# Transformer layer with relative-bias attention and parallel sign-weight feed-forward

A Trainium2 kernel in raw Bass, and a series of changes to it. Each change is traced through the code, then its result is given.

Sixteen chunks of 512 tokens are normalised, transposed and multiplied by the query, key, value and sign-weight feed-forward matrices; the queries and keys are split into three BF16 parts and stored in `parts_dram`, and the feed-forward result plus `x` goes to `base_dram`. Then 64 heads run: the stacked parts are loaded into `q_stack` and `k_stack`, a first pass over the scores finds each query's maximum, and a second pass forms exponentials and multiplies them by `v_ones`, whose columns of ones give the softmax denominator. A last loop projects the attention result and adds the stored base. The five engines each run their own instruction stream, and named semaphores with explicit counts order every hand-over between them. The loops over chunks and heads are `Fori` loops with separately written first or last passes, and `at_least` drops a wait whose value is a Python integer of zero or less.

## The inputs

The reference program's inputs, by name, type and shape:

~~~text
L0_attn_x: float32 [4, 2048, 256]
L0_attn_Wq: float32 [256, 256]
L0_attn_bq: float32 [256]
L0_attn_Wk: float32 [256, 256]
L0_attn_bk: float32 [256]
L0_attn_Wv: float32 [256, 256]
L0_attn_bv: float32 [256]
L0_attn_Wp: float32 [256, 256]
L0_attn_bp: float32 [256]
L0_attn_bias_table: float32 [499, 16]
L0_attn_temperature: float32 [1]
L0_ffn_w1: float32 [1024, 256]
L0_ffn_b1: float32 [1024]
L0_ffn_w2: float32 [256, 1024]
L0_ffn_b2: float32 [256]
~~~

## The kernel

This version passes the check below.

~~~python
from contextlib import ExitStack
import concourse.bass as bass
from concourse import mybir
ALU = mybir.AluOpType
ACT = mybir.ActivationFunctionType
AX = mybir.AxisListType
F32 = mybir.dt.float32
BF16 = mybir.dt.bfloat16
P = 128
BATCH, TOKENS, EMB = 4, 2048, 256
HEADS = 16
HDIM = EMB // HEADS
HIDDEN = 1024
TABLE = 499
EPS = 1e-5
KT = EMB // P
HT = HIDDEN // P
CHUNK = 512
TPC = CHUNK // P
CHUNKS = BATCH * TOKENS // CHUNK
CPB = TOKENS // CHUNK
NHEAD = BATCH * HEADS
QT = TOKENS // P
PARTS = 3
PAIRS = 6
SROWS = PAIRS * HDIM
MROWS = SROWS + PARTS
SLOTS = 3
VCOLS = 32
STEPS = QT
UNITS = 4
AHEAD = 4
FIRST_KEY = TOKENS - CHUNK
WWIDE = CHUNK + 3 * P
REV = CHUNK + P - 2
DELTA = 1024
ITEMS = 2 * KT
def at_least(engine, sem, value):
    if isinstance(value, int) and value <= 0:
        return
    engine.wait_ge(sem, value)
def build(nc, x, wq, bq, wk, bk, wv, bv, wp, bp, table, temperature, w1, b1, w2, b2, out):
    with ExitStack() as ctx:
        def sb(name, shape, dt=F32):
            return ctx.enter_context(nc.sbuf_tensor(name, shape, dt))
        def sem(name):
            return ctx.enter_context(nc.semaphore(name))
        parts_dram = nc.dram_tensor("parts_dram", [2, PARTS, BATCH * EMB, TOKENS], BF16).ap()
        base_dram = nc.dram_tensor("base_dram", [BATCH * TOKENS, EMB], F32).ap()
        delta_dram = nc.dram_tensor("delta_dram", [2, HEADS, DELTA], F32).ap()
        ident = sb("ident", [P, P])
        ident16 = sb("ident16", [P, P], BF16)
        scale = sb("scale", [P, 1])
        wproj = sb("wproj", [P, KT, EMB])
        vo = sb("vo", [P, NHEAD, QT, HDIM])
        wq_sb = sb("wq_sb", [P, KT, EMB])
        wk_sb = sb("wk_sb", [P, KT, EMB])
        wv_sb = sb("wv_sb", [P, KT, EMB])
        sign1 = sb("sign1", [P, KT, HIDDEN], BF16)
        sign2 = sb("sign2", [P, HT, EMB])
        alpha1 = sb("alpha1", [P, HT])
        alpha2 = sb("alpha2", [P, KT])
        alpha2_row = sb("alpha2_row", [P, EMB])
        bq_col = sb("bq_col", [P, KT])
        bk_col = sb("bk_col", [P, KT])
        b1_col = sb("b1_col", [P, HT])
        bv_row = sb("bv_row", [P, EMB])
        b2_row = sb("b2_row", [P, EMB])
        bp_row = sb("bp_row", [P, EMB])
        x_in = sb("x_in", [P, 2, TPC, EMB])
        stats = sb("stats", [P, TPC, 6])
        wait_here = sb("wait_here", [P, 1])
        moments = sb("moments", [P, TPC, 2])
        std = sb("std", [P, TPC])
        rstd = sb("rstd", [P, TPC])
        eps_col = sb("eps_col", [P, 1])
        xn = sb("xn", [P, TPC, EMB])
        xt = sb("xt", [P, KT, CHUNK])
        xt_rest = sb("xt_rest", [P, KT, CHUNK])
        xt_parts = sb("xt_parts", [P, PARTS, KT, CHUNK], BF16)
        hid = sb("hid", [P, HT, CHUNK])
        qk_val = sb("qk_val", [P, 2, CHUNK])
        qk_rest = sb("qk_rest", [P, 2, CHUNK])
        qk_part = sb("qk_part", [P, 2, PARTS, CHUNK], BF16)
        base = sb("base", [P, TPC, EMB])
        stack_room = sb("stack_room", [P, 2, SLOTS, TOKENS], BF16)
        q_stack = stack_room[:, 0]
        k_stack = stack_room[:, 1]
        exps = sb("exps", [P, 2, TOKENS])
        v_ones = sb("v_ones", [P, QT, VCOLS])
        bias_max = sb("bias_max", [P, WWIDE])
        bias_exp = sb("bias_exp", [P, CHUNK])
        peaks = sb("peaks", [P, QT, UNITS])
        peak = sb("peak", [P, QT])
        zeros = sb("zeros", [P, QT])
        neg_peak = sb("neg_peak", [P, 2, QT])
        peak_parts = sb("peak_parts", [P, P // QT, QT], BF16)
        peak_rows = sb("peak_rows", [PARTS * QT, P], BF16)
        att_t = sb("att_t", [P, CHUNK])
        rden = sb("rden", [P, TPC, CPB])
        w1_raw = exps[:, 0].rearrange("p (t c) -> p t c", t=HT)
        w2_raw = exps[:, 1].rearrange("p (t c) -> p t c", t=KT)
        sgn_pos = hid[:, 0:4].rearrange("p a b -> p (a b)")
        sgn_neg = hid[:, 4:8].rearrange("p a b -> p (a b)")
        table_in = qk_val[:, 0, 0:4 * HEADS].rearrange("p (t h) -> p t h", t=4)
        table_t = xn[0:HEADS].rearrange("p a b -> p (a b)")
        delta = xt_rest[0:HEADS].rearrange("p a b -> p (a b)")
        delta_rev = qk_rest[0:HEADS].rearrange("p a b -> p (a b)")
        diag = base[:, 0:KT, 0:P]
        all_ones = base[:, KT, 0:P]
        o_in = xn
        o_t = xt
        base_in = x_in
        ps = ctx.enter_context(nc.psum_tensor("ps", [P, 8, CHUNK], F32))
        w_loaded = sem("w_loaded")
        consts = sem("consts")
        ident_ok = sem("ident_ok")
        setup_step = sem("setup_step")
        signs_ok = sem("signs_ok")
        alpha2_turned = sem("alpha2_turned")
        sign_turned = sem("sign_turned")
        sign_copied = sem("sign_copied")
        table_turned = sem("table_turned")
        delta_ok = sem("delta_ok")
        delta_stored = sem("delta_stored")
        x_loaded = sem("x_loaded")
        ln_step = sem("ln_step")
        var_ok = sem("var_ok")
        std_ok = sem("std_ok")
        xn_ok = sem("xn_ok")
        xt_turned = sem("xt_turned")
        xt_ok = sem("xt_ok")
        xt_step = sem("xt_step")
        xt_parts_ok = sem("xt_parts_ok")
        qkv_ready = sem("qkv_ready")
        qkv_taken = sem("qkv_taken")
        h_ready = sem("h_ready")
        h_taken = sem("h_taken")
        y_ready = sem("y_ready")
        y_taken = [sem("y_taken0"), sem("y_taken1")]
        split_step = sem("split_step")
        split_ok = sem("split_ok")
        base_step = sem("base_step")
        base_ok = sem("base_ok")
        base_stored = sem("base_stored")
        part_stored = [sem("part_stored0"), sem("part_stored1")]
        stack_loaded = sem("stack_loaded")
        bias_max_loaded = sem("bias_max_loaded")
        bias_exp_loaded = sem("bias_exp_loaded")
        ones_ok = sem("ones_ok")
        unit_ready = sem("unit_ready")
        unit_done = sem("unit_done")
        peak_ok = sem("peak_ok")
        peak_step = sem("peak_step")
        peak_split = sem("peak_split")
        peak_turned = sem("peak_turned")
        peak_copied = sem("peak_copied")
        peak_loaded = sem("peak_loaded")
        scores_ready = [sem("scores_ready0"), sem("scores_ready1")]
        scores_biased = sem("scores_biased")
        exp_done = [sem("exp_done0"), sem("exp_done1")]
        v_copied = sem("v_copied")
        pv_done = sem("pv_done")
        att_copied = sem("att_copied")
        att_turned = sem("att_turned")
        rden_ok = sem("rden_ok")
        att_ok = sem("att_ok")
        base_loaded = [sem("base_loaded0"), sem("base_loaded1")]
        o_copied = sem("o_copied")
        o_turned = sem("o_turned")
        ot_ok = [sem("ot_ok0"), sem("ot_ok1")]
        proj_ready = sem("proj_ready")
        out_ok = sem("out_ok")
        out_stored = [sem("out_stored0"), sem("out_stored1")]
        x_rows = x.rearrange("b (g t p) c -> p (b g) t c", t=TPC, p=P)
        out_rows = out.rearrange("b (g t p) c -> p (b g) t c", t=TPC, p=P)
        base_rows = base_dram.rearrange("(g t p) c -> p g t c", t=TPC, p=P)
        LOADS = 15
        TURNS = 2 * HT * KT
        block = ctx.enter_context(nc.Block())
        @block.sync
        def _(sp):
            def row(v):
                return bass.AP(tensor=v.tensor, offset=v.offset, ap=[[0, P], [1, v.shape[0]]])
            def weight(w):
                return w.rearrange("(t p) c -> p t c", p=P)
            sp.dma_start(x_in[:, 0], x_rows[:, 0]).then_inc(x_loaded, 16)
            sp.dma_start(w1_raw, w1.rearrange("(t p) c -> p t c", p=P)).then_inc(w_loaded, 16)
            sp.dma_start(w2_raw, w2.rearrange("(t p) c -> p t c", p=P)).then_inc(w_loaded, 16)
            sp.dma_start(table_in[:, 0:3], table[0:3 * P, :].rearrange("(t p) h -> p t h", p=P)).then_inc(w_loaded, 16)
            sp.dma_start(table_in[0:TABLE - 3 * P, 3], table[3 * P:TABLE, :]).then_inc(w_loaded, 16)
            sp.dma_start(scale[:, :], row(temperature)).then_inc(w_loaded, 16)
            sp.dma_start(b1_col[:, :], b1.rearrange("(t p) -> p t", p=P),
                         allow_slow_non_contiguous=True).then_inc(w_loaded, 16)
            sp.dma_start(bq_col[:, :], bq.rearrange("(t p) -> p t", p=P),
                         allow_slow_non_contiguous=True).then_inc(w_loaded, 16)
            sp.dma_start(bk_col[:, :], bk.rearrange("(t p) -> p t", p=P),
                         allow_slow_non_contiguous=True).then_inc(w_loaded, 16)
            sp.dma_start(bv_row[:, :], row(bv)).then_inc(w_loaded, 16)
            sp.dma_start(b2_row[:, :], row(b2)).then_inc(w_loaded, 16)
            sp.dma_start(bp_row[:, :], row(bp)).then_inc(w_loaded, 16)
            sp.dma_start(wq_sb[:], weight(wq)).then_inc(w_loaded, 16)
            sp.dma_start(wk_sb[:], weight(wk)).then_inc(w_loaded, 16)
            sp.dma_start(wv_sb[:], weight(wv)).then_inc(w_loaded, 16)
            sp.dma_start(wproj[:], weight(wp)).then_inc(w_loaded, 16)
            sp.wait_ge(delta_ok, 1)
            sp.dma_start(delta_dram[0], delta).then_inc(delta_stored, 16)
            sp.dma_start(delta_dram[1], delta_rev).then_inc(delta_stored, 16)
            sp.wait_ge(delta_stored, 32)
            def load_x(c):
                sp.dma_start(x_in[:, bass.ds(c % 2, 1)], x_rows[:, bass.ds(c, 1)]).then_inc(x_loaded, 16)
            def store_parts(c):
                rows = (c // CPB) * EMB
                cols = (c % CPB) * CHUNK
                for i in range(ITEMS):
                    sp.wait_ge(split_ok, ITEMS * c + i + 1)
                    dst = parts_dram[i // KT, :, bass.ds(rows + (i % KT) * P, P), bass.ds(cols, CHUNK)]
                    sp.dma_start(dst.rearrange("a r c -> r a c"), qk_part[:, i % 2]).then_inc(part_stored[i % 2], 16)
            def store_base(c):
                sp.wait_ge(base_ok, c + 1)
                sp.dma_start(base_rows[:, bass.ds(c, 1)], base[:]).then_inc(base_stored, 16)
            load_x(1)
            store_parts(0)
            with sp.Fori(1, CHUNKS - 1) as c:
                store_base(c - 1)
                load_x(c + 1)
                store_parts(c)
            store_base(CHUNKS - 2)
            store_parts(CHUNKS - 1)
            store_base(CHUNKS - 1)
            for i in range(2):
                sp.wait_ge(part_stored[i], 16 * 2 * CHUNKS)
            sp.wait_ge(base_stored, 16 * CHUNKS)
            def load_stack(n):
                slot = n % SLOTS
                at_least(sp, stack_loaded, 16 * 12 * n)
                at = 0
                for a in range(PARTS):
                    k = PARTS - a
                    for j in range(k):
                        sp.dma_start(q_stack[at + j * HDIM:at + (j + 1) * HDIM, bass.ds(slot, 1), :],
                                     parts_dram[0, a, bass.ds(n * HDIM, HDIM), :]).then_inc(stack_loaded, 16)
                    for j in range(k):
                        sp.dma_start(k_stack[at + j * HDIM:at + (j + 1) * HDIM, bass.ds(slot, 1), :],
                                     parts_dram[1, j, bass.ds(n * HDIM, HDIM), :]).then_inc(stack_loaded, 16)
                    at += k * HDIM
            def toeplitz(which, n, width):
                r = delta_dram[which, bass.ds(n % HEADS, 1), 0:width]
                return bass.AP(tensor=r.tensor, offset=r.offset, ap=[[1, P], [1, width]])
            def load_bias_max(n):
                if not isinstance(n, int) or n > 0:
                    sp.wait_ge(unit_done, 64 * (n - 1) + 16)
                sp.dma_start(bias_max[:, :], toeplitz(0, n, WWIDE)).then_inc(bias_max_loaded, 16)
            def load_bias_exp(n):
                at_least(sp, scores_biased, 4 * n)
                sp.dma_start(bias_exp[:, :], toeplitz(1, n, CHUNK)).then_inc(bias_exp_loaded, 16)
            def load_peak(n):
                sp.wait_ge(peak_copied, n + 1)
                dst = q_stack[SROWS:MROWS, bass.ds(n % SLOTS, 1), :].rearrange("a s (t p) -> a (s t) p", p=P)
                sp.dma_start(dst, peak_rows[:, :]).then_inc(peak_loaded, 16)
            load_stack(0)
            load_bias_max(0)
            load_stack(1)
            load_bias_max(1)
            load_peak(0)
            def head_loads(n, stack=True, peaks_too=True):
                if stack:
                    at_least(sp, scores_ready[1], QT * n)
                    load_stack(n + 2)
                load_bias_exp(n)
                if stack:
                    load_bias_max(n + 2)
                if peaks_too:
                    load_peak(n + 1)
            head_loads(0)
            with sp.Fori(1, NHEAD - 2) as n:
                head_loads(n)
            head_loads(NHEAD - 2, stack=False)
            head_loads(NHEAD - 1, stack=False, peaks_too=False)
            def load_base(g, j):
                sp.dma_start(base_in[:, j], base_rows[:, bass.ds(g, 1)]).then_inc(base_loaded[j], 16)
            def store_out(g, j):
                sp.wait_ge(out_ok, g + 1)
                sp.dma_start(out_rows[:, bass.ds(g, 1)], base_in[:, j]).then_inc(out_stored[j], 16)
            load_base(0, 0)
            load_base(1, 1)
            with sp.Fori(0, CHUNKS // 2 - 1) as r:
                for j in range(2):
                    store_out(2 * r + j, j)
                    sp.wait_ge(out_stored[j], 16 * (r + 1))
                    load_base(2 * r + j + 2, j)
            for j in range(2):
                store_out(CHUNKS - 2 + j, j)
            for j in range(2):
                sp.wait_ge(out_stored[j], 16 * (CHUNKS // 2))
        @block.tensor
        def _(pe):
            pe.wait_ge(ident_ok, 2)
            pe.wait_ge(w_loaded, 16 * LOADS)
            for t in range(4):
                rows = P if t < 3 else TABLE - 3 * P
                last = pe.transpose(ps[0:HEADS, 7, t * P:t * P + rows], table_in[0:rows, t, :], ident[0:rows, 0:rows])
            last.then_inc(table_turned, 1)
            pe.wait_ge(alpha2_turned, 1)
            for k in range(KT):
                last = pe.matmul(ps[:, 6, k * P:(k + 1) * P], all_ones, diag[:, k], start=True, stop=True)
            last.then_inc(alpha2_turned, 1)
            pe.wait_ge(signs_ok, 1)
            for b in range(TURNS):
                if b >= 4:
                    pe.wait_ge(sign_copied, b - 3)
                second, t = divmod(b, TURNS // 2)
                src = sgn_pos if not second else sgn_neg
                pe.transpose(ps[:, b % 4, 0:P], src[:, t * P:(t + 1) * P], ident[:, :]).then_inc(sign_turned, 1)
            def turn_x(c):
                pe.wait_ge(xn_ok, c + 1)
                for k in range(KT):
                    at_least(pe, xt_ok, KT * c - KT + k + 1)
                    for t in range(TPC):
                        last = pe.transpose(ps[:, k, t * P:(t + 1) * P], xn[:, t, k * P:(k + 1) * P], ident[:, :])
                    last.then_inc(xt_turned, 1)
            def qkv(c):
                pe.wait_ge(xt_ok, KT * (c + 1))
                for i in range(ITEMS + 2):
                    if i < 4:
                        at_least(pe, h_taken, HT * c - 4 + (i + 2) % 4 + 1)
                    else:
                        pe.wait_ge(qkv_taken, 6 * c + i - 3)
                    bank = 2 + i % 4
                    if i < ITEMS:
                        w = wq_sb if i < KT else wk_sb
                        for k in range(KT):
                            last = pe.matmul(ps[:, bank, :], w[:, k, (i % KT) * P:(i % KT + 1) * P], xt[:, k, :],
                                             start=(k == 0), stop=(k == KT - 1))
                    else:
                        for t in range(2):
                            tile = 2 * (i - ITEMS) + t
                            for k in range(KT):
                                last = pe.matmul(ps[:, bank, t * EMB:(t + 1) * EMB], xt[:, k, tile * P:(tile + 1) * P],
                                                 wv_sb[:, k, :], start=(k == 0), stop=(k == KT - 1))
                    last.then_inc(qkv_ready, 1)
            def hidden(c):
                pe.wait_ge(xt_parts_ok, KT * (c + 1))
                for m in range(HT):
                    i = ITEMS + 2 + m
                    if m < 4:
                        pe.wait_ge(qkv_taken, 6 * c + i - 3)
                    else:
                        pe.wait_ge(h_taken, HT * c + m - 3)
                    for k in range(KT):
                        for a in range(PARTS):
                            last = pe.matmul(ps[:, 2 + i % 4, :], sign1[:, k, m * P:(m + 1) * P], xt_parts[:, a, k, :],
                                             start=(k == 0 and a == 0), stop=(k == KT - 1 and a == PARTS - 1))
                    last.then_inc(h_ready, 1)
            def ffn_out(c):
                pe.wait_ge(h_taken, HT * (c + 1))
                for j in range(2):
                    at_least(pe, y_taken[j], c)
                    for t in range(2):
                        tile = 2 * j + t
                        for m in range(HT):
                            last = pe.matmul(ps[:, 6 + j, t * EMB:(t + 1) * EMB], hid[:, m, tile * P:(tile + 1) * P],
                                             sign2[:, m, :], start=(m == 0), stop=(m == HT - 1))
                    last.then_inc(y_ready, 1)
            pe.wait_ge(sign_copied, TURNS)
            pe.wait_ge(consts, 1)
            turn_x(0)
            qkv(0)
            hidden(0)
            def chunk(c):
                turn_x(c)
                ffn_out(c - 1)
                qkv(c)
                hidden(c)
            chunk(1)
            with pe.Fori(2, CHUNKS) as c:
                chunk(c)
            ffn_out(CHUNKS - 1)
            for j in range(2):
                pe.wait_ge(y_taken[j], CHUNKS)
            pe.wait_ge(ones_ok, 3)
            def units(n, s):
                if s == 0:
                    pe.wait_ge(stack_loaded, 16 * 12 * (n + 1))
                for u in range(UNITS):
                    at = 64 * n + UNITS * s + u
                    at_least(pe, unit_done, at - 1)
                    pe.matmul(ps[:, 4 + u % 2, :], q_stack[0:SROWS, bass.ds(n % SLOTS, 1), s * P:(s + 1) * P],
                              k_stack[0:SROWS, bass.ds(n % SLOTS, 1), u * CHUNK:(u + 1) * CHUNK],
                              start=True, stop=True).then_inc(unit_ready, 1)
                    yield
            def turn_peak(n):
                pe.wait_ge(peak_split, n + 1)
                at_least(pe, att_ok, n - 1)
                pe.transpose(ps[:, 7, :].bitcast(BF16)[:, 0:P],
                             peak_parts[:].rearrange("p a t -> p (a t)"), ident16[:, :]).then_inc(peak_turned, 1)
            def scores(n, kt, half):
                if kt == 0 and half == 0:
                    pe.wait_ge(peak_loaded, 16 * (n + 1))
                at_least(pe, exp_done[half], QT * n + kt)
                for j in range(2):
                    at = (2 * half + j) * CHUNK
                    last = pe.matmul(ps[:, 2 * half + j, :], k_stack[0:MROWS, bass.ds(n % SLOTS, 1), kt * P:(kt + 1) * P],
                                     q_stack[0:MROWS, bass.ds(n % SLOTS, 1), at:at + CHUNK], start=True, stop=True)
                last.then_inc(scores_ready[half], 1)
            def times_v(n, kt):
                for half in range(2):
                    pe.wait_ge(exp_done[half], QT * n + kt + 1)
                if kt % 8 == 0:
                    pe.wait_ge(v_copied, 2 * n + kt // 8 + 1)
                if kt == 0:
                    at_least(pe, att_copied, n)
                for c in range(CPB):
                    last = pe.matmul(ps[c * VCOLS:(c + 1) * VCOLS, 6, :], v_ones[:, kt, :],
                                     exps[:, kt % 2, c * CHUNK:(c + 1) * CHUNK], start=(kt == 0), stop=(kt == QT - 1))
                last.then_inc(pv_done, 1)
            def turn_att(n):
                pe.wait_ge(att_copied, n + 1)
                pe.wait_ge(peak_copied, min(n + 2, NHEAD) if isinstance(n, int) else n + 2)
                for t in range(TPC):
                    last = pe.transpose(ps[:, 7, t * P:(t + 1) * P], att_t[:, t * P:(t + 1) * P], ident[:, :])
                last.then_inc(att_turned, 1)
            def drain(g):
                for _ in g:
                    pass
            def head(n, first=False, ahead2=True, ahead1=True, more=True):
                for kt in range(1, STEPS + 1):
                    nxt, k = (n, kt) if kt < STEPS else (n + 1, 0)
                    if kt <= STEPS - AHEAD:
                        work = units(n + 1, kt + AHEAD - 1) if ahead1 else iter(())
                    else:
                        work = units(n + 2, kt - (STEPS - AHEAD) - 1) if ahead2 else iter(())
                    for half in range(2):
                        if kt < STEPS or more:
                            scores(nxt, k, half)
                        next(work, None)
                    drain(work)
                    if kt == 2 and not first:
                        turn_att(n - 1)
                    if kt == STEPS - AHEAD + 2 and ahead1:
                        turn_peak(n + 1)
                    times_v(n, kt - 1)
            for s in range(STEPS):
                drain(units(0, s))
            for s in range(AHEAD):
                drain(units(1, s))
                if s == 0:
                    turn_peak(0)
            for half in range(2):
                scores(0, 0, half)
            head(0, first=True)
            with pe.Fori(1, NHEAD - 2) as n:
                head(n)
            head(NHEAD - 2, ahead2=False)
            head(NHEAD - 1, ahead2=False, ahead1=False, more=False)
            turn_att(NHEAD - 1)
            pe.wait_ge(att_ok, NHEAD)
            def turn_o(g):
                pe.wait_ge(o_copied, g + 1)
                for k in range(KT):
                    at_least(pe, ot_ok[k], g)
                    for t in range(TPC):
                        last = pe.transpose(ps[:, k, t * P:(t + 1) * P], o_in[:, t, k * P:(k + 1) * P], ident[:, :])
                    last.then_inc(o_turned, 1)
            def project(g):
                for k in range(KT):
                    pe.wait_ge(ot_ok[k], g + 1)
                for j in range(2):
                    at_least(pe, out_ok, g)
                    for t in range(2):
                        for k in range(KT):
                            tile = 2 * j + t
                            last = pe.matmul(ps[:, 2 + j, t * EMB:(t + 1) * EMB], o_t[:, k, tile * P:(tile + 1) * P],
                                             wproj[:, k, :], start=(k == 0), stop=(k == KT - 1))
                    last.then_inc(proj_ready, 1)
            turn_o(0)
            project(0)
            with pe.Fori(1, CHUNKS) as g:
                turn_o(g)
                project(g)
        @block.scalar
        def _(act):
            def turned_signs(b):
                act.wait_ge(sign_turned, b + 1)
                second, t = divmod(b, TURNS // 2)
                if not second:
                    dst = sign1[:, t % KT, (t // KT) * P:(t // KT + 1) * P]
                else:
                    dst = sign2[:, t % HT, (t // HT) * P:(t // HT + 1) * P]
                act.activation(dst, ps[:, b % 4, 0:P], ACT.Copy).then_inc(sign_copied, 1)
            for b in range(TURNS):
                turned_signs(b)
            def root(c):
                act.wait_ge(var_ok, c + 1)
                act.activation(std[:, :], moments[:, :, 1], ACT.Sqrt, bias=eps_col[:, 0:1]).then_inc(std_ok, 1)
            def take_xt(c):
                at_least(act, qkv_ready, 6 * c)
                at_least(act, xt_parts_ok, KT * c)
                for k in range(KT):
                    act.wait_ge(xt_turned, KT * c + k + 1)
                    act.activation(xt[:, k, :], ps[:, k, :], ACT.Copy).then_inc(xt_ok, 1)
            def gelus(c, more=True):
                at_least(act, y_ready, 2 * c)
                for m in range(HT):
                    act.wait_ge(h_ready, HT * c + m + 1)
                    act.activation(hid[:, m, :], ps[:, 2 + (ITEMS + 2 + m) % 4, :], ACT.Gelu,
                                   bias=b1_col[:, m:m + 1], scale=alpha1[:, m:m + 1]).then_inc(h_taken, 1)
                    if m == 3 and more:
                        root(c + 1)
            act.wait_ge(consts, 1)
            root(0)
            take_xt(0)
            gelus(0)
            with act.Fori(1, CHUNKS - 1) as c:
                take_xt(c)
                gelus(c)
            take_xt(CHUNKS - 1)
            gelus(CHUNKS - 1, more=False)
            def exp(n, kt):
                at_least(act, pv_done, QT * n + kt - 1)
                for half in range(2):
                    act.wait_ge(scores_ready[half], QT * n + kt + 1)
                    if half == 0 and kt >= QT - 4:
                        act.wait_ge(scores_biased, 4 * n + kt - (QT - 4) + 1)
                    act.activation(exps[:, kt % 2, half * 2 * CHUNK:(half + 1) * 2 * CHUNK],
                                   ps[:, 2 * half:2 * half + 2, :].rearrange("p a b -> p (a b)"),
                                   ACT.Exp).then_inc(exp_done[half], 1)
            def take_att(n):
                act.wait_ge(pv_done, QT * (n + 1))
                at_least(act, att_turned, n)
                act.activation(att_t[:, :], ps[:, 6, :], ACT.Copy).then_inc(att_copied, 1)
            def take_peak(n):
                act.wait_ge(peak_turned, n + 1)
                at_least(act, peak_loaded, 16 * n)
                act.activation(peak_rows[:, :], ps[:, 7, :].bitcast(BF16)[0:PARTS * QT, 0:P],
                               ACT.Copy).then_inc(peak_copied, 1)
            def head(n, first=False, ahead=True, more=True):
                for kt in range(1, STEPS + 1):
                    if kt == 1 and not first:
                        take_att(n - 1)
                    if kt < STEPS:
                        exp(n, kt)
                    elif more:
                        exp(n + 1, 0)
                    if kt == STEPS - AHEAD + 2 and ahead:
                        take_peak(n + 1)
            take_peak(0)
            exp(0, 0)
            head(0, first=True)
            with act.Fori(1, NHEAD - 1) as n:
                head(n)
            head(NHEAD - 1, ahead=False, more=False)
            take_att(NHEAD - 1)
            act.wait_ge(att_ok, NHEAD)
            def copy_o(g):
                at_least(act, o_turned, KT * g)
                for t in range(TPC):
                    last = act.activation(o_in[:, t, :].rearrange("p (h d) -> p h d", h=HEADS),
                                          vo[:, bass.ds((g // CPB) * HEADS, HEADS),
                                             bass.ds((g % CPB) * TPC + t, 1), :].rearrange("p h o d -> p h (o d)"),
                                          ACT.Copy)
                last.then_inc(o_copied, 1)
            copy_o(0)
            with act.Fori(1, CHUNKS) as g:
                copy_o(g)
        @block.vector
        def _(dve):
            count = [0]
            def link(ins):
                count[0] += 1
                ins.then_inc(setup_step, 1)
                dve.wait_ge(setup_step, count[0])
            dve.memset(eps_col[:, :], EPS)
            dve.memset(all_ones, 1.0)
            link(dve.memset(delta[:, :], 0.0))
            link(dve.memset(delta_rev[:, :], 0.0))
            dve.wait_ge(w_loaded, 16 * LOADS)
            link(dve.tensor_scalar(scale[:, :], scale[:, :], 0.1, 10.0, ALU.max, ALU.min))
            link(dve.tensor_scalar(scale[:, :], scale[:, :], float(EMB) ** 0.5, None, ALU.mult))
            link(dve.reciprocal(scale[:, :], scale[:, :]))
            for t in range(HT):
                last = dve.scalar_tensor_tensor(out=hid[:, t, 0:EMB], in0=w1_raw[:, t, :], scalar=-1.0, in1=w1_raw[:, t, :],
                                                op0=ALU.mult, op1=ALU.max)
            link(last)
            link(dve.tensor_reduce(alpha1[:, :], hid[:, :, 0:EMB], AX.X, ALU.add))
            link(dve.tensor_scalar(alpha1[:, :], alpha1[:, :], 1.0 / EMB, None, ALU.mult))
            link(dve.scalar_tensor_tensor(out=sgn_pos, in0=exps[:, 1], scalar=-1.0, in1=exps[:, 1],
                                          op0=ALU.mult, op1=ALU.max))
            link(dve.tensor_reduce(alpha2[:, :], sgn_pos.rearrange("p (t c) -> p t c", t=KT), AX.X, ALU.add))
            link(dve.tensor_scalar(alpha2[:, :], alpha2[:, :], 1.0 / HIDDEN, None, ALU.mult))
            dve.wait_ge(ident_ok, 2)
            for k in range(KT):
                last = dve.tensor_scalar(diag[:, k], ident[:, :], alpha2[:, k:k + 1], None, ALU.mult)
            link(last)
            dve.engine_nop().then_inc(alpha2_turned, 1)
            for raw, dst in ((exps[:, 0], sgn_pos), (exps[:, 1], sgn_neg)):
                link(dve.tensor_scalar(dst, raw, 0.0, None, ALU.is_gt))
                link(dve.tensor_scalar(raw, raw, 0.0, None, ALU.is_lt))
                link(dve.tensor_tensor(dst, dst, raw, ALU.subtract))
            dve.engine_nop().then_inc(signs_ok, 1)
            dve.wait_ge(table_turned, 1)
            link(dve.tensor_copy(table_t[:, 0:TABLE], ps[0:HEADS, 7, 0:TABLE]))
            link(dve.tensor_scalar(delta[:, 0:TABLE], table_t[:, 0:TABLE], table_t[:, TABLE - 1:TABLE],
                                   scale[0:HEADS, 0:1], ALU.subtract, ALU.mult))
            link(dve.tensor_copy(delta_rev[:, 0:REV + 1], delta[:, REV::-1]))
            dve.engine_nop().then_inc(delta_ok, 1)
            dve.wait_ge(alpha2_turned, 2)
            link(dve.tensor_copy(alpha2_row[:, :], ps[:, 6, 0:EMB]))
            link(dve.tensor_tensor(b2_row[:, :], b2_row[:, :], bp_row[:, :], ALU.add))
            dve.engine_nop().then_inc(consts, 1)
            def layernorm(c, steps):
                dve.wait_ge(x_loaded, 16 * (c + 1))
                slot = bass.ds(c % 2, 1)
                for t in range(TPC):
                    last = dve.bn_stats(stats[:, t, :], x_in[:, slot, t, :].rearrange("p a c -> p (a c)"))
                    last.then_inc(ln_step, 1)
                dve.wait_ge(ln_step, steps + TPC)
                dve.memset(wait_here[:, :], 0.0)
                for t in range(TPC):
                    last = dve.bn_aggr(moments[:, t, :], stats[:, t, :])
                last.then_inc(var_ok, 1)
                dve.wait_ge(std_ok, c + 1)
                dve.reciprocal(rstd[:, :], std[:, :]).then_inc(ln_step, 1)
                dve.wait_ge(ln_step, steps + TPC + 1)
                at_least(dve, xt_turned, KT * c)
                for t in range(TPC):
                    last = dve.tensor_scalar(xn[:, t, :], x_in[:, slot, t, :].rearrange("p a c -> p (a c)"),
                                             moments[:, t, 0:1], rstd[:, t:t + 1], ALU.subtract, ALU.mult)
                last.then_inc(xn_ok, 1)
            LN_STEPS = TPC + 1
            def split_xt(c):
                at_least(dve, h_ready, HT * c)
                done = 3 * c
                for k in range(KT):
                    dve.wait_ge(xt_ok, KT * c + k + 1)
                    dve.tensor_copy(xt_parts[:, 0, k, :], xt[:, k, :]).then_inc(xt_step, 1)
                    dve.wait_ge(xt_step, 3 * (KT * c + k) + 1)
                    dve.tensor_tensor(xt_rest[:, k, :], xt[:, k, :], xt_parts[:, 0, k, :], ALU.subtract).then_inc(xt_step, 1)
                    dve.wait_ge(xt_step, 3 * (KT * c + k) + 2)
                    dve.tensor_copy(xt_parts[:, 1, k, :], xt_rest[:, k, :]).then_inc(xt_step, 1)
                    dve.wait_ge(xt_step, 3 * (KT * c + k) + 3)
                    dve.tensor_tensor(xt_parts[:, 2, k, :], xt_rest[:, k, :], xt_parts[:, 1, k, :],
                                      ALU.subtract).then_inc(xt_parts_ok, 1)
            def take_qkv(c):
                for i in range(ITEMS + 2):
                    dve.wait_ge(qkv_ready, 6 * c + i + 1)
                    src = ps[:, 2 + i % 4, :]
                    if i < ITEMS:
                        at_least(dve, split_ok, ITEMS * c + i - 1)
                        b = (bq_col if i < KT else bk_col)[:, i % KT:i % KT + 1]
                        if i < KT:
                            dve.tensor_scalar(qk_val[:, i % 2, :], src, b, scale[:, 0:1], ALU.add,
                                              ALU.mult).then_inc(qkv_taken, 1)
                        else:
                            dve.tensor_scalar(qk_val[:, i % 2, :], src, b, None, ALU.add).then_inc(qkv_taken, 1)
                    else:
                        for t in range(2):
                            kt = (c % CPB) * TPC + 2 * (i - ITEMS) + t
                            last = dve.tensor_tensor(
                                vo[:, bass.ds((c // CPB) * HEADS, HEADS), bass.ds(kt, 1), :].rearrange("p h o d -> p h (o d)"),
                                src[:, t * EMB:(t + 1) * EMB].rearrange("p (h d) -> p h d", h=HEADS),
                                bv_row[:, :].rearrange("p (h d) -> p h d", h=HEADS), ALU.add)
                        last.then_inc(qkv_taken, 1)
            def take_y(c):
                at_least(dve, base_stored, 16 * c)
                for j in range(2):
                    dve.wait_ge(y_ready, 2 * c + j + 1)
                    dve.tensor_tensor(base[:, 2 * j:2 * j + 2, :], ps[:, 6 + j, :].rearrange("p (t c) -> p t c", t=2),
                                      alpha2_row[:, None, :].to_broadcast([P, 2, EMB]), ALU.mult).then_inc(y_taken[j], 1)
            dve.wait_ge(delta_stored, 32)
            layernorm(0, 0)
            split_xt(0)
            take_qkv(0)
            layernorm(1, LN_STEPS)
            def chunk(c):
                split_xt(c)
                take_y(c - 1)
                take_qkv(c)
                layernorm(c + 1, LN_STEPS * (c + 1))
            chunk(1)
            with dve.Fori(2, CHUNKS - 1) as c:
                chunk(c)
            split_xt(CHUNKS - 1)
            take_y(CHUNKS - 2)
            take_qkv(CHUNKS - 1)
            take_y(CHUNKS - 1)
            dve.memset(v_ones[:, :, HDIM:VCOLS], 1.0).then_inc(ones_ok, 1)
            dve.memset(k_stack[SROWS:MROWS, :, :], 1.0).then_inc(ones_ok, 1)
            def units(n, s):
                if s == 0:
                    at_least(dve, peak_ok, n)
                for u in range(UNITS):
                    at = 64 * n + UNITS * s + u
                    dve.wait_ge(unit_ready, at + 1)
                    src = ps[:, 4 + u % 2, :]
                    if s < 4 and u == UNITS - 1:
                        if s == 0:
                            dve.wait_ge(bias_max_loaded, 16 * (n + 1))
                        top = P * s + CHUNK - 1
                        stop = top - CHUNK
                        dve.memset(wait_here[:, :], 0.0)
                        rev = bias_max[:, top:(stop if stop >= 0 else None):-1]
                        dve.tensor_tensor_reduce(out=src, in0=src, in1=rev, scale=1.0, scalar=-3.0e38,
                                                 op0=ALU.add, op1=ALU.max,
                                                 accum_out=peaks[:, s, u:u + 1]).then_inc(unit_done, 1)
                    else:
                        dve.tensor_reduce(peaks[:, s, u:u + 1], src, AX.X, ALU.max).then_inc(unit_done, 1)
            def take_max(n):
                dve.wait_ge(unit_done, 64 * (n + 1))
                at_least(dve, peak_split, n)
                dve.tensor_reduce(peak[:, :], peaks[:, :, :], AX.X, ALU.max).then_inc(peak_ok, 1)
            def bias_scores(n, kt):
                t = kt - (QT - 4)
                if t == 0:
                    dve.wait_ge(bias_exp_loaded, 16 * (n + 1))
                dve.wait_ge(scores_ready[0], QT * n + kt + 1)
                width = P * (t + 1)
                dve.tensor_tensor(ps[:, 0, 0:width], ps[:, 0, 0:width], bias_exp[:, width - 1::-1],
                                  ALU.add).then_inc(scores_biased, 1)
            def normalise(n):
                dve.wait_ge(att_turned, n + 1)
                att = ps[:, 7, :].rearrange("p (t c d) -> p t c d", t=TPC, c=CPB)
                dve.reciprocal(rden[:, :, :], att[:, :, :, HDIM]).then_inc(rden_ok, 1)
                dve.wait_ge(rden_ok, n + 1)
                dst = vo[:, bass.ds(n, 1), :, :].rearrange("p n (c t) d -> p t (n c) d", t=TPC)
                for t in range(TPC):
                    last = dve.tensor_tensor(dst[:, t], att[:, t, :, 0:HDIM],
                                             rden[:, t, :, None].to_broadcast([P, CPB, HDIM]), ALU.mult)
                last.then_inc(att_ok, 1)
            def head(n, first=False, ahead2=True, ahead1=True):
                for kt in range(1, STEPS + 1):
                    if QT - 4 <= kt < STEPS:
                        bias_scores(n, kt)
                    if kt <= STEPS - AHEAD:
                        if ahead1:
                            units(n + 1, kt + AHEAD - 1)
                            if kt == STEPS - AHEAD:
                                take_max(n + 1)
                    elif ahead2:
                        units(n + 2, kt - (STEPS - AHEAD) - 1)
                    if kt == 3 and not first:
                        normalise(n - 1)
            for s in range(STEPS):
                units(0, s)
            take_max(0)
            for s in range(AHEAD):
                units(1, s)
            head(0, first=True)
            with dve.Fori(1, NHEAD - 2) as n:
                head(n)
            head(NHEAD - 2, ahead2=False)
            head(NHEAD - 1, ahead2=False, ahead1=False)
            normalise(NHEAD - 1)
            def sum_out(r):
                for i in range(2):
                    g = 2 * r + i
                    at_least(dve, proj_ready, 2 * g)
                    for k in range(KT):
                        dve.wait_ge(o_turned, KT * g + k + 1)
                        dve.tensor_copy(o_t[:, k, :], ps[:, k, :]).then_inc(ot_ok[k], 1)
                    dve.wait_ge(base_loaded[i], 16 * (r + 1))
                    for j in range(2):
                        dve.wait_ge(proj_ready, 2 * g + j + 1)
                        dst = base_in[:, i, 2 * j:2 * j + 2, :].rearrange("p t c -> p (t c)")
                        last = dve.tensor_tensor(dst, ps[:, 2 + j, :], dst, ALU.add)
                    last.then_inc(out_ok, 1)
            sum_out(0)
            with dve.Fori(1, CHUNKS // 2) as r:
                sum_out(r)
        @block.gpsimd
        def _(pool):
            def convert(out, in_):
                shape = list(in_.shape)
                zero = zeros[:, 0:1] if len(shape) == 2 else zeros[:, None, 0:1]
                return pool.tensor_tensor(out, in_, zero.to_broadcast(shape), ALU.add)
            for m in (ident, ident16):
                pool.memset(m[:, :], 0.0).then_inc(split_step, 1)
            pool.memset(peak_parts[:], 0.0).then_inc(ones_ok, 1)
            pool.memset(zeros[:, :], 0.0).then_inc(split_step, 1)
            pool.wait_ge(split_step, 3)
            for m in (ident, ident16):
                pool.affine_select(out=m[:, :], in_=m[:, :], compare_op=ALU.not_equal, fill=1.0, base=0,
                                   pattern=[[-1, P]], channel_multiplier=1).then_inc(ident_ok, 1)
            pool.wait_ge(consts, 1)
            def add_base(c):
                slot = bass.ds(c % 2, 1)
                for j in range(2):
                    pool.wait_ge(y_taken[j], c + 1)
                pool.tensor_tensor(base[:], base[:], x_in[:, slot].rearrange("p a t c -> p (a t) c"),
                                   ALU.add).then_inc(base_step, 1)
                pool.wait_ge(base_step, c + 1)
                pool.tensor_tensor(base[:], base[:], b2_row[:, None, :].to_broadcast([P, TPC, EMB]),
                                   ALU.add).then_inc(base_ok, 1)
            def split_qk(c):
                for i in range(ITEMS):
                    at = ITEMS * c + i
                    s = i % 2
                    done = 3 + 3 * at
                    pool.wait_ge(qkv_taken, 6 * c + i + 1)
                    at_least(pool, part_stored[s], 16 * (2 * c + i // 2))
                    convert(qk_part[:, s, 0, :], qk_val[:, s, :]).then_inc(split_step, 1)
                    pool.wait_ge(split_step, done + 1)
                    pool.tensor_tensor(qk_rest[:, s, :], qk_val[:, s, :], qk_part[:, s, 0, :],
                                       ALU.subtract).then_inc(split_step, 1)
                    pool.wait_ge(split_step, done + 2)
                    convert(qk_part[:, s, 1, :], qk_rest[:, s, :]).then_inc(split_step, 1)
                    pool.wait_ge(split_step, done + 3)
                    pool.tensor_tensor(qk_part[:, s, 2, :], qk_rest[:, s, :], qk_part[:, s, 1, :],
                                       ALU.subtract).then_inc(split_ok, 1)
            split_qk(0)
            with pool.Fori(1, CHUNKS) as c:
                add_base(c - 1)
                split_qk(c)
            add_base(CHUNKS - 1)
            def copy_v(n, part):
                at_least(pool, pv_done, QT * n - (8 if part == 0 else 0))
                rows = slice(8 * part, 8 * part + 8)
                convert(v_ones[:, rows, 0:HDIM],
                                 vo[:, bass.ds(n, 1), rows, :].rearrange("p n t d -> p (n t) d")).then_inc(v_copied, 1)
            def split_peak(n):
                pool.wait_ge(peak_ok, n + 1)
                at_least(pool, peak_turned, n)
                steps = 4 * n
                pool.tensor_tensor(neg_peak[:, 0, :], zeros[:, :], peak[:, :], ALU.subtract).then_inc(peak_step, 1)
                pool.wait_ge(peak_step, steps + 1)
                convert(peak_parts[:, 0, :], neg_peak[:, 0, :]).then_inc(peak_step, 1)
                pool.wait_ge(peak_step, steps + 2)
                pool.tensor_tensor(neg_peak[:, 1, :], neg_peak[:, 0, :], peak_parts[:, 0, :],
                                   ALU.subtract).then_inc(peak_step, 1)
                pool.wait_ge(peak_step, steps + 3)
                convert(peak_parts[:, 1, :], neg_peak[:, 1, :]).then_inc(peak_step, 1)
                pool.wait_ge(peak_step, steps + 4)
                pool.tensor_tensor(peak_parts[:, 2, :], neg_peak[:, 1, :], peak_parts[:, 1, :],
                                   ALU.subtract).then_inc(peak_split, 1)
            pool.wait_ge(qkv_taken, 6 * CHUNKS)
            copy_v(0, 0)
            copy_v(0, 1)
            split_peak(0)
            with pool.Fori(1, NHEAD) as n:
                copy_v(n, 0)
                split_peak(n)
                copy_v(n, 1)
_INS = ['L0_attn_x', 'L0_attn_Wq', 'L0_attn_bq', 'L0_attn_Wk', 'L0_attn_bk', 'L0_attn_Wv', 'L0_attn_bv', 'L0_attn_Wp',
        'L0_attn_bp', 'L0_attn_bias_table', 'L0_attn_temperature', 'L0_ffn_w1', 'L0_ffn_b1', 'L0_ffn_w2', 'L0_ffn_b2']
def kernel(**inputs):
    import numpy as _np
    import concourse.bacc as _bacc
    from concourse import mybir as _mybir
    from concourse.bass_utils import run_bass_kernel_spmd as _run
    nc = _bacc.Bacc("TRN2", target_bir_lowering=False, num_devices=1)
    arrays, args = {}, []
    for name in _INS:
        a = _np.ascontiguousarray(inputs[name])
        arrays[f"in_{name}_dram"] = a
        args.append(nc.dram_tensor(f"in_{name}_dram", a.shape, _mybir.dt.from_np(a.dtype), kind="ExternalInput").ap())
    args.append(nc.dram_tensor("out_0_dram", (BATCH, TOKENS, EMB), F32, kind="ExternalOutput").ap())
    build(nc, *args)
    r = _run(nc, [arrays], core_ids=[0])
    return r.results[0]["out_0_dram"]
~~~

## The check

Each version is built for the chip and then run in the instruction-level simulator with its race detector on. The run must end, and the outputs must be finite and agree with the reference within bounds. A version can fail by a data race (a PSUM bank conflict among them), a semaphore race, a deadlock, NaN or inf, wrong values, a read of memory that it has not written, or a refusal by the build. The simulator fills memory that was never written with NaN and refuses most reads of bytes that still belong to an earlier tile.

## Change 1, to the kernel above

~~~diff
--- before.py
+++ after.py
@@ -233,7 +233,6 @@
             sp.wait_ge(base_stored, 16 * CHUNKS)
             def load_stack(n):
                 slot = n % SLOTS
-                at_least(sp, stack_loaded, 16 * 12 * n)
                 at = 0
                 for a in range(PARTS):
                     k = PARTS - a
@@ -367,14 +366,11 @@
             turn_x(0)
             qkv(0)
             hidden(0)
-            def chunk(c):
+            with pe.Fori(1, CHUNKS) as c:
                 turn_x(c)
                 ffn_out(c - 1)
                 qkv(c)
                 hidden(c)
-            chunk(1)
-            with pe.Fori(2, CHUNKS) as c:
-                chunk(c)
             ffn_out(CHUNKS - 1)
             for j in range(2):
                 pe.wait_ge(y_taken[j], CHUNKS)
@@ -473,9 +469,7 @@
                             last = pe.matmul(ps[:, 2 + j, t * EMB:(t + 1) * EMB], o_t[:, k, tile * P:(tile + 1) * P],
                                              wproj[:, k, :], start=(k == 0), stop=(k == KT - 1))
                     last.then_inc(proj_ready, 1)
-            turn_o(0)
-            project(0)
-            with pe.Fori(1, CHUNKS) as g:
+            with pe.Fori(0, CHUNKS) as g:
                 turn_o(g)
                 project(g)
         @block.scalar
@@ -552,17 +546,15 @@
             head(NHEAD - 1, ahead=False, more=False)
             take_att(NHEAD - 1)
             act.wait_ge(att_ok, NHEAD)
-            def copy_o(g):
+            with act.Fori(0, CHUNKS) as g:
                 at_least(act, o_turned, KT * g)
+                src = vo[:, bass.ds((g // CPB) * HEADS, HEADS), bass.ds((g % CPB) * TPC, TPC), :]
                 for t in range(TPC):
                     last = act.activation(o_in[:, t, :].rearrange("p (h d) -> p h d", h=HEADS),
                                           vo[:, bass.ds((g // CPB) * HEADS, HEADS),
                                              bass.ds((g % CPB) * TPC + t, 1), :].rearrange("p h o d -> p h (o d)"),
                                           ACT.Copy)
                 last.then_inc(o_copied, 1)
-            copy_o(0)
-            with act.Fori(1, CHUNKS) as g:
-                copy_o(g)
         @block.vector
         def _(dve):
             count = [0]
@@ -672,14 +664,11 @@
             split_xt(0)
             take_qkv(0)
             layernorm(1, LN_STEPS)
-            def chunk(c):
+            with dve.Fori(1, CHUNKS - 1) as c:
                 split_xt(c)
                 take_y(c - 1)
                 take_qkv(c)
                 layernorm(c + 1, LN_STEPS * (c + 1))
-            chunk(1)
-            with dve.Fori(2, CHUNKS - 1) as c:
-                chunk(c)
             split_xt(CHUNKS - 1)
             take_y(CHUNKS - 2)
             take_qkv(CHUNKS - 1)
@@ -751,7 +740,7 @@
             head(NHEAD - 2, ahead2=False)
             head(NHEAD - 1, ahead2=False, ahead1=False)
             normalise(NHEAD - 1)
-            def sum_out(r):
+            with dve.Fori(0, CHUNKS // 2) as r:
                 for i in range(2):
                     g = 2 * r + i
                     at_least(dve, proj_ready, 2 * g)
@@ -764,9 +753,6 @@
                         dst = base_in[:, i, 2 * j:2 * j + 2, :].rearrange("p t c -> p (t c)")
                         last = dve.tensor_tensor(dst, ps[:, 2 + j, :], dst, ALU.add)
                     last.then_inc(out_ok, 1)
-            sum_out(0)
-            with dve.Fori(1, CHUNKS // 2) as r:
-                sum_out(r)
         @block.gpsimd
         def _(pool):
             def convert(out, in_):
~~~

The change removes the `stack_loaded` wait at the head of `load_stack` and folds the separately written first passes of several chunk loops into `Fori` loops. Two things are to be checked: whether `stack_loaded` reaching `16 * 12 * (n + 1)` means that all twelve loads of head `n` have landed, and whether the waits built by `at_least` hold for the first pass of each folded loop.

`load_stack` issues 3 + 2 + 1 loads into `q_stack` and as many into `k_stack`. Each of the twelve carries `.then_inc(stack_loaded, 16)`, so one head adds 192. The sync engine runs `load_stack(0)`, then `load_bias_max(0)`, whose wait is skipped for the integer 0, then `load_stack(1)`. With the line at the head of the function removed, 24 loads can be in flight on one semaphore.

The Trainium skill's page "DMA: Bandwidth & Descriptors" says that the engines of a transfer finish independently, each adding 1, and that a second DMA on the same semaphore can fill the first one's count. In `units(0, 0)` the tensor engine waits for `stack_loaded` at 192. Head 0 with 184 and head 1 with 8 also make 192, and the matmul then reads rows of slot 0 that have not landed.

In the folded loops the waits that `at_least` used to drop, such as `y_taken[j]` for `ffn_out(0)` or `o_turned` at `KT * 0`, now have the value 0, which any count meets. Those waits hold; the `stack_loaded` wait is a semaphore race, and a chip could be harmed by it.

Verdict: it fails with a semaphore race.

Result: the version failed with a semaphore race.

~~~text
SemaphoreRace: PE (I-810) waits for semaphore $134 stack_loaded >= 192, which can be met by SP (I-174) (incremented it to 16), SP (I-175) (incremented it to 32), SP (I-176) (incremented it to 48), SP (I-177) (incremented it to 64), SP (I-178) (incremented it to 80), SP (I-179) (incremented it to 96), SP (I-180) (incremented it to 112), SP (I-181) (incremented it to 128), SP (I-182) (incremented it to 144), SP (I-183) (incremented it to 160), SP (I-184) (incremented it to 176), SP (I-185) (incremented it to 192) and also by SP (I-178) (incremented it to 80), SP (I-179) (incremented it to 96), SP (I-180) (incremented it to 112), SP (I-181) (incremented it to 128), SP (I-182) (incremented it to 144), SP (I-183) (incremented it to 160), SP (I-184) (incremented it to 176), SP (I-185) (incremented it to 192), SP (I-187) (incremented it to 208), SP (I-188) (incremented it to 224), SP (I-189) (incremented it to 240), SP (I-190) (incremented it to 256): on hardware the wait may pass after either.
~~~

## Change 2, to the kernel above

~~~diff
--- before.py
+++ after.py
@@ -776,8 +776,7 @@
             for m in (ident, ident16):
                 pool.memset(m[:, :], 0.0).then_inc(split_step, 1)
             pool.memset(peak_parts[:], 0.0).then_inc(ones_ok, 1)
-            pool.memset(zeros[:, :], 0.0).then_inc(split_step, 1)
-            pool.wait_ge(split_step, 3)
+            pool.wait_ge(split_step, 2)
             for m in (ident, ident16):
                 pool.affine_select(out=m[:, :], in_=m[:, :], compare_op=ALU.not_equal, fill=1.0, base=0,
                                    pattern=[[-1, P]], channel_multiplier=1).then_inc(ident_ok, 1)
@@ -795,10 +794,10 @@
                 for i in range(ITEMS):
                     at = ITEMS * c + i
                     s = i % 2
-                    done = 3 + 3 * at
+                    done = 2 + 3 * at
                     pool.wait_ge(qkv_taken, 6 * c + i + 1)
                     at_least(pool, part_stored[s], 16 * (2 * c + i // 2))
-                    convert(qk_part[:, s, 0, :], qk_val[:, s, :]).then_inc(split_step, 1)
+                    pool.tensor_copy(qk_part[:, s, 0, :], qk_val[:, s, :]).then_inc(split_step, 1)
                     pool.wait_ge(split_step, done + 1)
                     pool.tensor_tensor(qk_rest[:, s, :], qk_val[:, s, :], qk_part[:, s, 0, :],
                                        ALU.subtract).then_inc(split_step, 1)
~~~

The change deletes the memset of `zeros`, lowers the `split_step` base from 3 to 2, and makes the first conversion in `split_qk` a `pool.tensor_copy`. Two things are to be checked: whether each `split_step` wait still equals the increments issued before it, and whether every remaining read of `zeros`, in `convert` and in `split_peak`, finds it written.

Before the first `split_step` wait, the memsets of `ident` and `ident16` add 1 each, and the one of `peak_parts` counts on `ones_ok`. The wait for 2 therefore equals the increments. Each item of `split_qk` then adds three: the `tensor_copy`, the first subtraction and the second conversion. With `done = 2 + 3 * at` the waits for `done + 1`, `done + 2` and `done + 3` each match their producer, so the counts hold.

`zeros` was filled by `pool.memset(zeros[:, :], 0.0)`, which the diff deletes. Apart from its allocation, the lines that still name the buffer take it as an input: `convert` broadcasts `zeros[:, 0:1]` or `zeros[:, None, 0:1]`, and `split_peak` subtracts `peak` from `zeros[:, :]`.

In `split_qk(0)` at `i = 0` the first conversion no longer touches it. Two steps later `convert(qk_part[:, s, 1, :], qk_rest[:, s, :])` adds `zeros[:, 0:1]`, before any call of `copy_v` or `split_peak`. That operand is memory that was never written, so the addition reads uninitialised bytes. A chip would add whatever lay there.

Verdict: it reads memory that it has not written, or goes out of bounds.

Result: the version read memory that it had not written, or went out of bounds.

~~~text
RuntimeError: Attempt to read data for sbuf tensor zeros (id: 48) accessed memory that's uninitialized
~~~

## Change 3, to the kernel above

~~~diff
--- before.py
+++ after.py
@@ -372,13 +372,10 @@
                 ffn_out(c - 1)
                 qkv(c)
                 hidden(c)
-            chunk(1)
-            with pe.Fori(2, CHUNKS) as c:
-                chunk(c)
             ffn_out(CHUNKS - 1)
             for j in range(2):
                 pe.wait_ge(y_taken[j], CHUNKS)
-            pe.wait_ge(ones_ok, 3)
+            pe.wait_ge(ones_ok, 2)
             def units(n, s):
                 if s == 0:
                     pe.wait_ge(stack_loaded, 16 * 12 * (n + 1))
@@ -392,7 +389,7 @@
             def turn_peak(n):
                 pe.wait_ge(peak_split, n + 1)
                 at_least(pe, att_ok, n - 1)
-                pe.transpose(ps[:, 7, :].bitcast(BF16)[:, 0:P],
+                pe.transpose(ps[:, 7, :].bitcast(BF16)[0:PARTS * QT, 0:P],
                              peak_parts[:].rearrange("p a t -> p (a t)"), ident16[:, :]).then_inc(peak_turned, 1)
             def scores(n, kt, half):
                 if kt == 0 and half == 0:
~~~

The change deletes the tensor engine's `chunk(1)` call and the `Fori` loop after it, lowers its `ones_ok` wait to 2, and narrows the `turn_peak` output to `PARTS * QT` partitions. Two things are to be checked: whether the tensor engine still issues the work of `chunk` for every chunk after the first, and whether the `turn_peak` output shape matches the transpose of `peak_parts`.

`CHUNKS` is 4 * 2048 / 512 = 16. After the deletion `chunk` is defined but not called, so the tensor engine issues `turn_x(0)`, `qkv(0)` and `hidden(0)` and goes straight to `ffn_out(CHUNKS - 1)`. That waits for `h_taken` at 8 * 16 = 128, while `hidden(0)` raises `h_ready` only 8 times, and `gelus` answers each with one `h_taken`. A run would stall there, but every instruction has to be built before any of them runs.

`peak_parts` has shape `[P, P // QT, QT]`, which is 128 by 8 by 16. The view `"p a t -> p (a t)"` is therefore 128 partitions by 128 columns, of which the first `PARTS * QT` = 48 hold the parts and the rest the zeros of the memset. The Trainium skill's page "TensorE: Matmul & The Clock Gate" gives a transpose as `out = in.T @ identity`, so the result has 128 partitions, one per column of the input.

The new output `[0:PARTS * QT, 0:P]` names 48 partitions. The shapes disagree at the first call, `turn_peak(0)`, and the build refuses the instruction.

Verdict: the build refuses it.

Result: the version was refused by the build.

~~~text
AssertionError: matmul output partition dimension mismatch: expected 128 (lhsT free dimension), but got 48
  line 854, in kernel: build(nc, *args)
  line 296, in build: @block.tensor
  line 445, in _: turn_peak(0)
  line 392, in turn_peak: pe.transpose(ps[:, 7, :].bitcast(BF16)[0:PARTS * QT, 0:P],
~~~

## Change 4, to the kernel above

~~~diff
--- before.py
+++ after.py
@@ -803,7 +803,7 @@
                     pool.tensor_tensor(qk_rest[:, s, :], qk_val[:, s, :], qk_part[:, s, 0, :],
                                        ALU.subtract).then_inc(split_step, 1)
                     pool.wait_ge(split_step, done + 2)
-                    convert(qk_part[:, s, 1, :], qk_rest[:, s, :]).then_inc(split_step, 1)
+                    pool.tensor_copy(qk_part[:, s, 1, :], qk_rest[:, s, :]).then_inc(split_step, 1)
                     pool.wait_ge(split_step, done + 3)
                     pool.tensor_tensor(qk_part[:, s, 2, :], qk_rest[:, s, :], qk_part[:, s, 1, :],
                                        ALU.subtract).then_inc(split_ok, 1)
@@ -815,7 +815,7 @@
             def copy_v(n, part):
                 at_least(pool, pv_done, QT * n - (8 if part == 0 else 0))
                 rows = slice(8 * part, 8 * part + 8)
-                convert(v_ones[:, rows, 0:HDIM],
+                pool.tensor_copy(v_ones[:, rows, 0:HDIM],
                                  vo[:, bass.ds(n, 1), rows, :].rearrange("p n t d -> p (n t) d")).then_inc(v_copied, 1)
             def split_peak(n):
                 pool.wait_ge(peak_ok, n + 1)
~~~

The change replaces `convert` with `pool.tensor_copy` for the second part in `split_qk` and for the copy into `v_ones` in `copy_v`. Two things are to be checked: whether `qk_part[:, s, 1, :]` receives the BF16 value of `qk_rest` that the last subtraction assumes, and whether the `copy_v` source view of `vo` matches `v_ones[:, rows, 0:HDIM]` element for element.

`qk_rest` is F32 and `qk_part` is BF16, so the copy into `qk_part[:, s, 1, :]` stores `qk_rest` in BF16. The last subtraction reads `qk_rest[:, s, :]` and that stored part, so the third part is the remainder against what was really written. Three memsets raise `split_step` to 3 at the start, and each item adds three more. With `done = 3 + 3 * at`, the copy's increment makes `done + 3`, for which the next line waits. The first `convert` still finds `zeros` written by its memset.

In `copy_v`, `vo` is `[P, 64, 16, 16]`. `vo[:, bass.ds(n, 1), rows, :]` is 1 by 8 by 16 per partition, and the rearrange makes it 8 by 16. `v_ones[:, rows, 0:HDIM]` is also 8 by 16, and both are F32, so the copy moves the same elements that adding zero did.

Part 0 waits for `pv_done` at 16n - 8, when rows 0 to 7 of head n - 1 are consumed, and part 1 at 16n. Each copy still adds one `v_copied`, and `times_v` waits for `2 * n + kt // 8 + 1`.

Verdict: it passes the check.

Result: the version passed the check.

## Change 5, on top of change 4

~~~diff
--- before.py
+++ after.py
@@ -367,14 +367,11 @@
             turn_x(0)
             qkv(0)
             hidden(0)
-            def chunk(c):
+            with pe.Fori(1, CHUNKS) as c:
                 turn_x(c)
                 ffn_out(c - 1)
                 qkv(c)
                 hidden(c)
-            chunk(1)
-            with pe.Fori(2, CHUNKS) as c:
-                chunk(c)
             ffn_out(CHUNKS - 1)
             for j in range(2):
                 pe.wait_ge(y_taken[j], CHUNKS)
@@ -473,9 +470,7 @@
                             last = pe.matmul(ps[:, 2 + j, t * EMB:(t + 1) * EMB], o_t[:, k, tile * P:(tile + 1) * P],
                                              wproj[:, k, :], start=(k == 0), stop=(k == KT - 1))
                     last.then_inc(proj_ready, 1)
-            turn_o(0)
-            project(0)
-            with pe.Fori(1, CHUNKS) as g:
+            with pe.Fori(0, CHUNKS) as g:
                 turn_o(g)
                 project(g)
         @block.scalar
@@ -552,17 +547,15 @@
             head(NHEAD - 1, ahead=False, more=False)
             take_att(NHEAD - 1)
             act.wait_ge(att_ok, NHEAD)
-            def copy_o(g):
+            with act.Fori(0, CHUNKS) as g:
                 at_least(act, o_turned, KT * g)
+                src = vo[:, bass.ds((g // CPB) * HEADS, HEADS), bass.ds((g % CPB) * TPC, TPC), :]
                 for t in range(TPC):
                     last = act.activation(o_in[:, t, :].rearrange("p (h d) -> p h d", h=HEADS),
                                           vo[:, bass.ds((g // CPB) * HEADS, HEADS),
                                              bass.ds((g % CPB) * TPC + t, 1), :].rearrange("p h o d -> p h (o d)"),
                                           ACT.Copy)
                 last.then_inc(o_copied, 1)
-            copy_o(0)
-            with act.Fori(1, CHUNKS) as g:
-                copy_o(g)
         @block.vector
         def _(dve):
             count = [0]
@@ -672,14 +665,11 @@
             split_xt(0)
             take_qkv(0)
             layernorm(1, LN_STEPS)
-            def chunk(c):
+            with dve.Fori(1, CHUNKS - 1) as c:
                 split_xt(c)
                 take_y(c - 1)
                 take_qkv(c)
                 layernorm(c + 1, LN_STEPS * (c + 1))
-            chunk(1)
-            with dve.Fori(2, CHUNKS - 1) as c:
-                chunk(c)
             split_xt(CHUNKS - 1)
             take_y(CHUNKS - 2)
             take_qkv(CHUNKS - 1)
@@ -751,7 +741,7 @@
             head(NHEAD - 2, ahead2=False)
             head(NHEAD - 1, ahead2=False, ahead1=False)
             normalise(NHEAD - 1)
-            def sum_out(r):
+            with dve.Fori(0, CHUNKS // 2) as r:
                 for i in range(2):
                     g = 2 * r + i
                     at_least(dve, proj_ready, 2 * g)
@@ -764,9 +754,6 @@
                         dst = base_in[:, i, 2 * j:2 * j + 2, :].rearrange("p t c -> p (t c)")
                         last = dve.tensor_tensor(dst, ps[:, 2 + j, :], dst, ALU.add)
                     last.then_inc(out_ok, 1)
-            sum_out(0)
-            with dve.Fori(1, CHUNKS // 2) as r:
-                sum_out(r)
         @block.gpsimd
         def _(pool):
             def convert(out, in_):
@@ -803,7 +790,7 @@
                     pool.tensor_tensor(qk_rest[:, s, :], qk_val[:, s, :], qk_part[:, s, 0, :],
                                        ALU.subtract).then_inc(split_step, 1)
                     pool.wait_ge(split_step, done + 2)
-                    pool.tensor_copy(qk_part[:, s, 1, :], qk_rest[:, s, :]).then_inc(split_step, 1)
+                    convert(qk_part[:, s, 1, :], qk_rest[:, s, :]).then_inc(split_step, 1)
                     pool.wait_ge(split_step, done + 3)
                     pool.tensor_tensor(qk_part[:, s, 2, :], qk_rest[:, s, :], qk_part[:, s, 1, :],
                                        ALU.subtract).then_inc(split_ok, 1)
~~~

The change folds separately written first passes into `Fori` loops on the tensor, scalar and vector engines, adds an unused `src` view, and returns one copy in `split_qk` to `convert`. Two things are to be checked: whether waits on `o_turned`, `ot_ok`, `out_ok` and `proj_ready` pass when the loop index is zero, and whether the folded chunk loops keep every semaphore count in step across engines.

In these loops the `Fori` index is not a Python integer, so `at_least` passes its value on to `wait_ge`. On the first trip these values are `KT * 0` for `o_turned`, 0 for `ot_ok[k]` and `out_ok`, and `2 * 0` for `proj_ready`, and a count of 0 meets each. The second half of the vector trip has `g = 1` and waits for `proj_ready` at 2, which `project(0)` supplies. The tensor and scalar loops over `g` make 16 trips, and the vector loop over `r` 8 trips of two.

The tensor loop now runs c = 1 to 15, the same chunks as one call plus 14 trips. With chunk 0 it raises `qkv_ready` 16 * 6 times, and the vector engine calls `take_qkv` 1 + 14 + 1 times. `ffn_out` runs 15 + 1 times and `take_y` 14 + 2.

On the first trip the `y_taken[j]` wait of `ffn_out(0)` and the `base_stored` wait of `take_y(0)` are for 0, and `turn_x(1)` waits for `xt_ok` at k + 1, which `take_xt(0)` gives. `layernorm(2, 10)` follows two calls of five `ln_step` each. The restored `convert` still adds one `split_step`, and `src` is only a view.

Verdict: it passes the check.

Result: the version passed the check.
